# A change to a kernel

A Trainium2 kernel in raw Bass. Each change is traced through the code before it is run; then its result is given, and at the end why.

## The kernel

This version passes the check below. Parts that the changes do not touch are left out, as marked.

~~~python
import math
from contextlib import ExitStack
from itertools import chain
import concourse.bass as bass
from concourse import mybir
ALU = mybir.AluOpType
ACT = mybir.ActivationFunctionType
AX = mybir.AxisListType
F32 = mybir.dt.float32
I32 = mybir.dt.int32
BF16 = mybir.dt.bfloat16
SP, DVE, ACTE, PEE = mybir.EngineType.SP, mybir.EngineType.DVE, mybir.EngineType.Activation, mybir.EngineType.PE
F16 = mybir.dt.float16
P = 128
N_NODES = 3125
N_BINS = -(-N_NODES // P)
N_ROWS = N_BINS * P
FULL = N_NODES // P
LAST = N_NODES - FULL * P
D = 128
# ... lines 21 to 23 left out
TILES = 4
# ... lines 25 to 27 left out
UNROLL = 16
GROUP = 8
WIDE = 2 * GROUP
N_FULL = -(-N_EDGES // HALF)
N_MAIN = -(-N_EDGES // BLOCK)
N_EXTRA = N_BINS - 1
# ... lines 34 to 39 left out
N_REL, N_BASES = 16, 8
HID1, HID2 = 32, 64
IN_D = EDGE_D + HID1
# ... lines 43 to 52 left out
MIXED = IN_TURN = list(range(N_BLOCKS))
# ... lines 54 to 83 left out
class Chain:
    def __init__(self, eng, sem):
        self.eng, self.sem, self.n = eng, sem, 0
    def do(self, ins):
        self.n += 1
        ins.then_inc(self.sem, 1)
        self.eng.wait_ge(self.sem, self.n)
class Core:
# ... lines 92 to 102 left out
    def ps(self, name, shape=(P, 512)):
        return self.ctx.enter_context(self.nc.psum_tensor(f"{self.tag}_ps_{name}", list(shape), F32))
    def sem(self, name):
        self.taken.append(self.nc.alloc_semaphore(name=f"{self.tag}_s_{name}"))
        return self.taken[-1]
    def sems(self, name, n):
        return [self.sem(f"{name}{i}") for i in range(n)]
    def block(self):
        return self.ctx.enter_context(self.nc.Block())
def constants(nc, g):
    with Core(nc, "con") as c:
        s_c = c.sem("c")
# ... lines 115 to 163 left out
def block_tables(v, ch, g, sort, turn, bins_i, bins_f, starts):
    s_row, s_col, s_past, s_tab = turn
# ... lines 166 to 173 left out
    yield v.sem_inc(s_row, 1)
# ... lines 175 to 188 left out
def table_turns(pe, g, sort, turn):
    s_row, s_col, s_past, s_tab = turn
    pe.wait_ge(s_row, 1)
    pe.transpose(sort.p_total[0:N_BINS, P:2 * P], sort.blocks[:], g.ident[:]).then_inc(s_col, 1)
def table_sums(pe, g, sort, turn):
    s_row, s_col, s_past, s_tab = turn
    pe.wait_ge(s_past, 1)
    pe.matmul(sort.p_pos[:, 0:EXTRA], g.ones[0:N_BINS, :], sort.past[:], start=True, stop=True).then_inc(s_tab, 1)
def source_words(v, g, s_ord, s_res, s_src):
    def done(n):
        v.wait_ge(s_ord, n)
    v.tensor_tensor(g.X[:], g.X[:], g.H[:], ALU.add).then_inc(s_res, 1)
# ... lines 201 to 207 left out
        ins = v.tensor_single_scalar(p_i[:, bit:bit + 1], p_i[:, 0:1], bit, ALU.logical_shift_right)
# ... lines 209 to 261 left out
def relation_weights(v, g, s_in, s_wall):
    v.wait_ge(s_in, 32)
    per_base = g.coef[:].rearrange("p (r b) -> p r b", b=N_BASES)
    wide, n = [D, 4, D], 0
    for r in range(0, N_REL, 4):
        wall = g.wall[:, r:r + 4, :]
        for b in range(N_BASES):
            ge(v, s_wall, n)
            v.tensor_tensor(g.part[:] if b else wall, g.bases[:, b, :].unsqueeze(1).broadcast_to(wide),
                            per_base[:, r:r + 4, b:b + 1].broadcast_to(wide), ALU.mult).then_inc(s_wall, 1)
# ... lines 272 to 278 left out
def sort_rows(v, ch, here, there, width):
    size = 2
    while size <= width:
# ... lines 282 to 286 left out
        here, there = there, here
        step = half // 2
        while step:
# ... lines 290 to 292 left out
            here, there = there, here
# ... lines 294 to 296 left out
def exchange(v, s_ord, n, here, there, size, step, flip):
    ge(v, s_ord, n)
    if flip:
        a, b = (w.rearrange("p (n s) -> p n s", s=size) for w in (here, there))
        low, high, less, more = a[:, :, 0:step], a[:, :, size - 1:step - 1:-1], b[:, :, 0:step], b[:, :, step:size]
    else:
        a, b = (w.rearrange("p (n two s) -> p n two s", two=2, s=step) for w in (here, there))
        low, high, less, more = a[:, :, 0, :], a[:, :, 1, :], b[:, :, 0, :], b[:, :, 1, :]
    v.tensor_tensor(less, low, high, ALU.min)
    yield
    v.tensor_tensor(more, low, high, ALU.max).then_inc(s_ord, 1)
def ordered_rows(v, g, s_ord, n):
    here, there = g.words_in[:].bitcast(F32), g.words[:].bitcast(F32)
    size = 2
    while size <= WORDS:
        step = size // 2
        while step:
# ... lines 314 to 316 left out
            here, there, step = there, here, step // 2
# ... lines 318 to 323 left out
def merged_rows(v, g, s_mrg, s_swap):
    here, there = g.words[:].bitcast(F32), g.words_in[:].bitcast(F32)
# ... lines 326 to 328 left out
    for level in range(1, LEVELS + 1):
        for bit in range(level - 1, -1, -1):
# ... lines 331 to 341 left out
            v.scalar_tensor_tensor(there, here, own, turned, ALU.mult, ALU.min).then_inc(s_mrg, 1)
            n += 1
            here, there = there, here
        yield
        v.wait_ge(s_mrg, n)
        v.tensor_scalar(there, here, g.sign[:, 0:1], None, ALU.mult).then_inc(s_mrg, 1)
        n += 1
        here, there = there, here
        step = WORDS // 2
        while step:
# ... lines 352 to 355 left out
            here, there, step = there, here, step // 2
def swap_rows(sp, g, s_mrg, s_out, s_swap):
    here, there = g.words, g.words_in
    other = g.H[:].rearrange("p a f -> p (a f)")[:, 0:WORDS]
    n = 0
    for level in range(1, LEVELS + 1):
        for bit in range(level - 1, -1, -1):
# ... lines 363 to 366 left out
            here, there = there, here
        n += 1 + WORDS.bit_length() - 1
        if WORDS.bit_length() % 2:
            here, there = there, here
# ... lines 371 to 376 left out
def positions(v, ch, sort, pos_i, s_mm, s_pick, s_pos):
# ... lines 378 to 382 left out
    for a in range(N_BINS):
# ... lines 384 to 387 left out
        ins = v.scalar_tensor_tensor(sort.pick[:, a % PICKS, :], sort.rank[:], sort.base[0:SORT_P, a:a + 1],
                                     sort.in_bin[0], ALU.add, ALU.mult)
        ch.do(ins)
        v.sem_inc(s_pick, 1)
# ... lines 392 to 414 left out
def opening(nc, g, args, edges_dram, rec_d_dram):
    with Core(nc, "ord") as c:
# ... lines 417 to 439 left out
        ht, stage = c.sb("ht", [D, N_ROWS]), c.sb("stage", [P, N_BINS, HID1])
# ... lines 441 to 443 left out
        p_t, p_m = [c.ps(f"t{n}") for n in range(2)], [c.ps(f"m{n}") for n in range(3)]
        sort.p_before = p_t[0]
        s_dst, s_src, s_next, s_z, s_v, s_cnt, s_mm, s_flag, s_recs, s_out, s_emp, s_em, s_done, s_sc, s_id, s_vu, \
            s_w0, s_upick, s_upos, s_node, s_back, s_aims, s_tidy, s_put, s_slot, s_mean, s_std, s_rstd, s_h, s_t, \
            s_tc, s_m, s_mc, s_row, s_count, s_run = (
                c.sem(n) for n in
# ... lines 450 to 457 left out
        def _(sp):
# ... lines 459 to 465 left out
            sp.dma_start(g.X[0:LAST, FULL, :], args["x"][FULL * P:N_NODES, :]).then_inc(s_x[-1], 16)
# ... lines 467 to 484 left out
            for n in (3, len(groups) - 1):
                bins = slice(0 if n == 3 else 16, groups[n][-1] + 1)
                sp.wait_ge(s_mc, n + 1)
                sp.dma_start(table[:, bins, :], stage[:, bins, :]).then_inc(s_row, 16)
            sp.wait_ge(s_node, 16 * len(loads))
            sp.wait_ge(s_row, 32)
# ... lines 491 to 509 left out
        def _(act):
            act.wait_ge(s_dst, 16)
            act.copy(dst_f, dst_i[:]).then_inc(s_recs, 1)
            for n, bins in enumerate(chunks):
# ... lines 514 to 521 left out
                for a in bins:
                    ins = act.activation(g.TMP[:, a, :], g.X[:, a, :], ACT.Square, bias=g.mu[:, a:a + 1],
# ... lines 524 to 528 left out
            act.copy(recs[:, :, 0], src_i[:]).then_inc(s_recs, 1)
            act.wait_ge(s_rstd, 2)
            for n in range(len(groups) + 1):
                if n < len(groups):
                    for a in groups[n]:
                        ins = act.activation(g.H[:, a, :], g.X[:, a, :], ACT.Relu, bias=g.std[:, a:a + 1],
                                             scale=g.var[:, a:a + 1])
                    ins.then_inc(s_h, 1)
                if n:
                    bins = groups[n - 1]
                    act.wait_ge(s_t, n)
                    act.copy(ht[:, bins[0] * P:(bins[-1] + 1) * P],
                             p_t[(n - 1) % 2][:, 0:len(bins) * P]).then_inc(s_tc, 1)
        @block.vector
        def _(v):
            ch = Chain(v, s_v)
            v.memset(next_i[:], N_NODES).then_inc(s_z, 1)
            v.memset(g.X[:, FULL, :], 0.0).then_inc(s_z, 1)
# ... lines 547 to 552 left out
            for n, _ in enumerate(bin_counts(v, sort, s_count, 0)):
                if n == N_BINS - 6:
# ... lines 555 to 559 left out
                    ch.do(v.tensor_reduce(down[:], hot[:], AX.X, ALU.max))
# ... lines 561 to 566 left out
            v.sem_inc(s_cnt, 1)
            def keep_nodes(n):
                bins = groups[n]
                here, wide = slice(bins[0], bins[-1] + 1), [P, len(bins), IN_D]
                made = p_m[n % 3][:, 0:len(bins) * P].rearrange("p (a f) -> p a f", f=P)
                v.wait_ge(s_m, n + 1)
                v.tensor_copy(stage[:, here, :], made[:, :, 0:HID1])
                v.tensor_tensor(g.dst0[:, here, :], made[:, :, HID1:P],
                                g.bias0[:, HID1:P].unsqueeze(1).broadcast_to(wide), ALU.add).then_inc(s_mc, 1)
            v.wait_ge(s_w0, 80)
            v.wait_ge(s_mm, 1)
            for n, _ in enumerate(block_tables(v, ch, g, sort, turn, g.bin_d, bins_f, g.start)):
# ... lines 579 to 588 left out
            v.sem_inc(s_flag, 1)
            unsorted = v.value_load(g.unsorted[0:1, 0:1], min_val=0, max_val=1)
            with v.If(unsorted > 0):
# ... lines 592 to 594 left out
                v.sem_inc(s_done, 1)
                v.wait_ge(s_slot, 2)
                for n in range(2):
# ... lines 598 to 604 left out
                    v.sem_inc(s_tidy, 1)
# ... lines 606 to 609 left out
        def _(pe):
            def turn_nodes(n):
                pe.wait_ge(s_h, n + 1)
                if n >= 2:
                    pe.wait_ge(s_tc, n - 1)
                bins = groups[n]
                for a in bins:
                    mm = pe.transpose(p_t[n % 2][:, (a - bins[0]) * P:(a - bins[0] + 1) * P], g.H[:, a, :], g.ident[:])
                mm.then_inc(s_t, 1)
            def send_nodes(n):
                pe.wait_ge(s_tc, n + 1)
                if n >= 3:
                    pe.wait_ge(s_mc, n - 2)
                bins = groups[n]
                for a in bins:
                    mm = pe.matmul(p_m[n % 3][:, (a - bins[0]) * P:(a - bins[0] + 1) * P],
                                   ht[:, a * P:(a + 1) * P], g.w0[:], start=True, stop=True)
                mm.then_inc(s_m, 1)
# ... lines 628 to 645 left out
            with pe.If(unsorted > 0):
                pe.wait_ge(s_tc, len(groups))
# ... lines 648 to 651 left out
        def _(gp):
# ... lines 653 to 660 left out
            gp.memset(g.acc[:], 0.0)
# ... lines 662 to 681 left out
THREE = [range(a, min(a + 3, N_BINS)) for a in range(0, N_BINS, 3)]
def span(bins):
    return slice(bins[0], bins[-1] + 1)
class Norm:
    def __init__(self, nc, c, g, layer):
        self.g, self.layer = g, layer
        self.stats, self.mv = c.sb("stats", [P, N_BINS, 6]), c.sb("mv", [P, N_BINS, 2])
        self.eps = c.sb("eps", [P, 1])
        self.s_own, self.s_fin, self.s_var, self.s_std, self.s_rstd, self.s_h, self.s_shares = (
            c.sem(n) for n in "own fin var std rstd h shares".split())
    def begin(self, v):
        g = self.g
        self.ch = Chain(v, self.s_own)
        v.memset(self.eps[:], EPS)
        if self.layer > 1:
            self.heads = 4 if self.layer == 2 else 8
            self.f = D // self.heads
            self.den = g.den[:, :, 0:self.heads]
            sums = g.acc[:, :, 0:self.heads * (self.f + 1)].rearrange("p a (h f) -> p a h f", h=self.heads)
            self.sums, total = sums, sums[:, :, :, self.f]
# ... lines 702 to 730 stand in the diff
        self.ch.do(ins)
        for a in THREE[n]:
            ins = v.bn_aggr(self.mv[:, a, :], self.stats[:, a, :])
        ins.then_inc(self.s_var, 1)
    def deviation(self, act, n):
        act.wait_ge(self.s_var, n + 1)
        here = span(THREE[n])
        act.activation(self.g.std[:, here], self.mv[:, here, 1], ACT.Sqrt, bias=self.eps[:]).then_inc(self.s_std, 1)
    def scales(self, v, n):
        here = span(THREE[n])
        v.wait_ge(self.s_std, n + 1)
        self.ch.do(v.reciprocal(self.g.var[:, here], self.g.std[:, here]))
        v.scalar_tensor_tensor(self.g.mu[:, here], self.mv[:, here, 0], -1.0, self.g.var[:, here],
                               ALU.mult, ALU.mult).then_inc(self.s_rstd, 1)
    def apply(self, act, n):
        g = self.g
        act.wait_ge(self.s_rstd, n + 1)
# ... lines 748 to 757 stand in the diff
    for i, a in enumerate(THREE[n]):
        mm = pe.transpose(p_t[n % len(p_t)][:, i * P:(i + 1) * P], g.H[:, a, :], g.ident[:])
    mm.then_inc(s_t, 1)
def keep_three(act, ht, p_t, n, s_t, s_tc):
    bins = THREE[n]
    act.wait_ge(s_t, n + 1)
    act.copy(ht[:, bins[0] * P:(bins[-1] + 1) * P], p_t[n % len(p_t)][:, 0:len(bins) * P]).then_inc(s_tc, 1)
def attention_nodes(nc, g, layer, tables):
    heads = 4 if layer == 1 else 8
    f, wide = D // heads, D + 2 * heads
    with Core(nc, f"n{layer}") as c:
        norm = Norm(nc, c, g, layer)
        ht, w = c.sb("ht", [D, N_ROWS]), c.sb("w", [D, wide])
# ... lines 771 to 779 stand in the diff
            if layer == 2:
                v.wait_ge(s_w, 1)
            v.tensor_copy(w[:, 0:D], g.w1[:] if layer == 1 else p_w[:, 0:D]).then_inc(s_prod, 1)
            v.wait_ge(s_prod, 1)
            rows = g.a1 if layer == 1 else g.a2
            order = "p s (h f) -> p s h f" if layer == 1 else "p s (f h) -> p s h f"
            by_head = w[:, 0:D].rearrange("p (h f) -> p h f", h=heads)
            for side in range(2):
                ins = v.tensor_tensor(prod[:, side], by_head, rows[:].rearrange(order, h=heads)[:, side], ALU.mult)
            ins.then_inc(s_prod, 1)
# ... lines 790 to 801 stand in the diff
                if 0 <= n - 1 < len(THREE):
                    norm.apply(act, n - 1)
                if n < len(THREE):
                    norm.deviation(act, n)
                if 0 <= n - 2 < len(THREE):
                    keep_three(act, ht, p_t, n - 2, s_t, s_tc)
# ... lines 808 to 827 stand in the diff
                turn_three(pe, g, norm, p_t, n, s_tc, s_t)
                if n == 1:
                    pe.wait_ge(s_wc, 1)
                if n:
                    send(n - 1)
            send(len(THREE) - 1)
        @block.gpsimd
# ... lines 835 to 841 stand in the diff
                sp.wait_ge(s_one, 1)
            rows = tables.rearrange("(a n) f -> n a f", a=N_BINS)
# ... lines 844 to 849 stand in the diff
    return rec[:, o * TILES:(o + 1) * TILES, 1:2].bitcast(F32).broadcast_to([P, TILES, P])
def ge(eng, sem, value):
    if isinstance(value, int) and value <= 0:
        return
    eng.wait_ge(sem, value)
AT_ONCE = 4
def halves_of(nc, engine, table, order, most):
    held = {}
    def read(halves):
        return nc.values_load_multi_w_load_instructions(
            table[0:1, halves], [engine], min_val=0, max_val=most,
            skip_runtime_bounds_check_because="the table is clipped to this range where it is made")[1]
    def two(k):
        o = order[k]
        if o >= N_MAIN:
            return list(enumerate(read(slice(2 * o, 2 * o + 2))))
        at = o % AT_ONCE * 2
        if at == 0:
            held["main"] = read(slice(2 * o, 2 * (o + AT_ONCE)))
        return [(h, held["main"][at + h]) for h in real_halves(o)]
    return two
def starts_of(nc, engine, table):
    def two(o):
        e = 2 * (o - N_MAIN)
        return enumerate(nc.values_load_multi_w_load_instructions(
            table[0:1, e:e + 2], [engine], min_val=0, max_val=N_EDGES - P,
            skip_runtime_bounds_check_because="the table is clipped to this range where it is made")[1])
    return two
def tick(eng, sem):
    eng.sem_inc(sem, 1)
def gather_stage(gp, offsets, row, table, s_free, s_g, order, ready=None):
    def gather(k, q, b):
# ... lines 882 to 884 left out
        for t in real_tiles(order[k]):
            gp.indirect_dma_start(row[b][:, t, :], None, table,
# ... lines 887 to 890 left out
def last_halves(v, ch, g, c):
    ends, odd = g.ends, g.odd[:]
    own, more, at = c.sb("own", [P, N_BINS]), c.sb("more", [P, N_EXTRA]), c.sb("at", [P, N_EXTRA])
    v.tensor_copy(own[:, 0:1], ends[:, 0:1])
    ch.do(v.tensor_tensor(own[:, 1:N_BINS], ends[:, 1:N_BINS], ends[:, 0:N_EXTRA], ALU.subtract))
    ch.do(v.tensor_tensor(more[:], own[:, 1:N_BINS], own[:, 0:N_EXTRA], ALU.subtract))
    ch.do(v.tensor_tensor(more[:], more[:], odd, ALU.mult))
    ch.do(v.tensor_tensor(more[:], more[:], own[:, 0:N_EXTRA], ALU.add))
    v.tensor_single_scalar(g.seen[:], more[:], 0.0, ALU.is_gt)
# ... lines 900 to 902 left out
def edge_mlp(nc, g, args, edge_attr, edges_dram, rec_d_dram):
    with Core(nc, "mlp") as c:
        hot = [c.sb(f"hot{b}", [P, TILES, P]) for b in range(RING)]
        row = [c.sb(f"row{b}", [P, TILES, IN_D]) for b in range(UNROLL)]
# ... lines 907 to 915 left out
        p_row, p_h1, p_h2, p_sum = (c.ps(n) for n in "row h1 h2 sum".split())
        p_em, p_nm = (c.ps(n, (P, 2 * BLOCK))[:].rearrange("p (h f) -> p h f", h=2)[:, :, 0:HALF]
                      for n in ("em", "nm"))
        s_g, s_tick = c.sems("g", UNROLL), c.sem("tick")
        (s_init, s_hot, s_turn, s_turned, s_dst, s_h1, s_h1r, s_em, s_emr, s_h2, s_h2r, s_nm, s_nmr,
         s_sum, s_acc) = (c.sem(n) for n in
                          "init hot turn turned dst h1 h1r em emr h2 h2r nm nmr sum acc".split())
        s_e, s_r, s_aim = c.sems("e", UNROLL), c.sems("r", LAPS), c.sems("aim", UNROLL)
        s_x = c.sems("x", N_BLOCKS - N_MAIN)
        s_loc, s_hot_t, s_q, s_neg, s_ord, s_res, s_src = (
            c.sem(n) for n in "loc hot_t q neg ord res src".split())
        g.source = [g.H[0:SORT_P].rearrange("p a f -> p (a f)")[:, n * SORT_J:(n + 1) * SORT_J].bitcast(I32) for n in range(4)]
        block = c.block()
        src_rows = [r[:, :, EDGE_D:IN_D] for r in row]
# ... lines 930 to 941 left out
        def _(gp):
            gp.sem_inc(s_init, 1)
            unsorted = gp.value_load(g.unsorted[0:1, 0:1], min_val=0, max_val=1)
            gather = gather_stage(gp, source_of(g), src_rows, g.tab0, s_turn, s_g, MIXED, records(gp))
            def gather_edges(k, q, b):
                for t in real_tiles(MIXED[k]):
                    gp.indirect_dma_start(row[b][:, t, 0:EDGE_D], None, edge_attr,
# ... lines 949 to 956 left out
        def _(sp):
# ... lines 958 to 972 left out
            def load_run(k, q, b):
# ... lines 974 to 979 left out
                if o >= N_MAIN:
                    for h, start in starts(o):
                        sp.dma_start(row[b][:, h * HALF_TILES, 0:EDGE_D], edge_attr[bass.ds(start, P), :]).then_inc(s_e[b], 16)
                else:
                    for h in real_halves(o):
                        at, tiles = (2 * o + h) * HALF, slice(h * HALF_TILES, (h + 1) * HALF_TILES)
                        n = min(HALF, N_EDGES - at) // HALF_TILES
                        sp.dma_start(row[b][0:n, tiles, 0:EDGE_D],
# ... lines 988 to 1004 left out
            with sp.If(unsorted < 1):
                for n in range(AHEAD):
                    sp.sem_inc(s_r[n], 16)
# ... lines 1008 to 1012 left out
        def _(act):
            def turned(k, q, b):
                act.wait_ge(s_turn, k + 1)
                ge(act, s_h1, k - 1)
                wide = half_width(MIXED[k])
                act.copy(by_half(row_t[b % 2])[:, :, 0:wide], by_half(p_row)[0:IN_D, :, 0:wide]).then_inc(s_turned, 1)
            def h1_relu(k, q, b):
                act.wait_ge(s_h1, k + 1)
                ge(act, s_em, k - 1)
                wide = half_width(MIXED[k])
                act.activation(h1[b % 2][:, 0:wide], p_h1[0:2 * HID1, 0:wide], ACT.Relu).then_inc(s_h1r, 1)
            def em_relu(k, q, b):
                act.wait_ge(s_em, k + 1)
                ge(act, s_h2, k - 1)
                wide = half_width(MIXED[k])
                act.activation(by_half(em[b % 2])[:, :, 0:wide], p_em[:, :, 0:wide], ACT.Relu,
                               bias=g.be2[:]).then_inc(s_emr, 1)
            def h2_relu(k, q, b):
                act.wait_ge(s_h2, k + 1)
                ge(act, s_nm, k - 1)
                wide = half_width(MIXED[k])
                act.activation(h2[b % 2][:, 0:wide], p_h2[:, 0:wide], ACT.Relu).then_inc(s_h2r, 1)
            pipeline(act, [(1, turned), (3, h2_relu), (2, h1_relu), (2, em_relu)])
        @block.tensor
        def _(pe):
# ... lines 1038 to 1046 left out
            def sides(k):
                wide = half_width(MIXED[k])
                return [(n, slice(n * HALF, n * HALF + wide), p_h2[n * HID2:(n + 1) * HID2, 0:wide]) for n in range(2)]
            def firsts(k):
                wide = half_width(MIXED[k])
# ... lines 1052 to 1110 left out
        def _(v):
# ... lines 1112 to 1115 left out
            v.sem_inc(s_init, 1)
# ... lines 1117 to 1173 left out
def add_sum(nc, v, g, bin_of, p_sum, width, ring, s_sum, s_acc, s_tick):
    bins = halves_of(nc, DVE, bin_of, MIXED, N_BINS - 1)
    def fn(k, q, b):
        bank = p_sum if ring == 1 else p_sum[b % ring]
        tick(v, s_tick)
        both = bins(k)
        v.wait_ge(s_sum, k + 1)
        for h, a in both:
            ge(v, s_acc, 2 * k + h)
            there = g.acc[:, bass.ds(a, 1), 0:width]
            v.tensor_tensor(there, there, half_sum(bank, h, width).unsqueeze(1), ALU.add).then_inc(s_acc, 3 - len(both) if h == 0 else 1)
# ... lines 1185 to 1196 left out
HOTS = 8
# ... lines 1198 to 1201 left out
ORDER, REST = source_order(), list(range(EARLY, N_BLOCKS))
# ... lines 1203 to 1206 left out
def early_coefs(v, ch, g, one, prod, kind_i, kind, coef, s_in):
    word, most = g.word[:, 0:EARLY * TILES], EARLY * TILES // 2
    wide = [P, most, N_REL]
    one, prod = (x.rearrange("p (t r) -> p t r", r=N_REL) for x in (one, prod))
# ... lines 1211 to 1216 left out
        here = slice(n * most, (n + 1) * most)
# ... lines 1218 to 1222 left out
def relation(nc, g, args, tables, out):
    with Core(nc, "rel") as c:
        norm = Norm(nc, c, g, 3)
        ht = g.rec_d[:].rearrange("p a w -> p (a w)").bitcast(F32)[:, 0:N_ROWS]
        ring, banks = 3, 4
        stage = c.sb("stage", [P, ring, N_REL * D])
# ... lines 1229 to 1236 left out
        rows = c.sb("row", [P, UNROLL, TILES, D])
        row = [rows[:, b] for b in range(UNROLL)]
# ... lines 1239 to 1248 left out
        p_acc, p_x = c.ps("acc", (P, len(fours) * 4 * D)), c.ps("x")
        bank = [p_acc[:, n * 512:(n + 1) * 512] for n in range(len(fours))]
        p_m, p_t, sort.p_total, sort.p_pos = bank[0:banks], bank[4:5], bank[5], bank[6]
        s_v, s_t, s_tc, s_w, s_wc, s_m, s_mc, s_ma, s_cnt, s_in, s_row, s_node_i, s_early, s_tabs = (
            c.sem(n) for n in "v t tc w wc m mc ma cnt in row node_i early tabs".split())
        s_out, turn = c.sems("out", ring), c.sems("turn", 4)
        s_g, s_word = c.sems("g", UNROLL), c.sems("word", len(WORD_RUNS) + 1)
        s_ix, s_gap, s_hot, s_sum, s_node, s_loc, s_sums, s_o, s_chunk, s_turned, s_part, s_mix = (
            c.sem(n) for n in "ix gap hot sum node loc sums o chunk turned part mix".split())
# ... lines 1258 to 1263 left out
        def _(sp):
# ... lines 1265 to 1269 left out
            for a in range(N_BINS):
                if a in (1, 2, 4):
                    n = (1, 2, 4).index(a)
                    here = slice(THREE[3 * n][0], THREE[3 * n + 2][-1] + 1)
                    sp.wait_ge(norm.s_h, 3 * n + 3)
                    sp.dma_start(by_node[:, here, :], g.H[:, here, :]).then_inc(s_row, 16)
                ge(sp, s_mc, copies(True, a, 3))
                sp.wait_ge(s_ma, copies(False, a, 3))
                sp.dma_start(by_bin[a], stage[:, a % ring, :]).then_inc(s_out[a % ring], 16)
# ... lines 1279 to 1284 left out
            for n, bins in enumerate(fours):
                last = min(bins[-1] + 1, FULL)
                sp.wait_ge(s_sums, n + 1)
                if bins[0] < last:
                    sp.dma_start(out[bins[0] * P:last * P, :].rearrange("(a b) f -> b a f", b=P),
                                 g.X[:, bins[0]:last, :]).then_inc(s_o, 16)
            sp.dma_start(out[FULL * P:N_NODES, :], g.X[0:LAST, FULL, :]).then_inc(s_o, 16)
            sp.wait_ge(s_o, 16 * len(fours))
            sp.wait_ge(s_row, 48)
        @block.gpsimd
        def _(gp):
            norm.add_shares(gp)
            gp.wait_ge(s_node_i, 1)
            gp.wait_ge(s_row, 48)
            for o in range(EARLY):
                if o == 2 * each:
                    gp.wait_ge(s_t, len(THREE))
# ... lines 1302 to 1307 left out
            for r, o in enumerate(REST):
# ... lines 1309 to 1311 left out
                for t in real_tiles(o):
                    at = o * TILES + t
                    gp.indirect_dma_start(row[r % UNROLL][:, t, :], None, tables,
# ... lines 1315 to 1317 left out
        def _(act):
            def scaled(n):
                if n < len(THREE):
                    norm.deviation(act, n)
                if 0 < n <= len(THREE):
                    norm.apply(act, n - 1)
            for n in range(5):
                scaled(n)
                if n == 1:
                    keep_three(act, ht, p_t, 0, s_t, s_tc)
            for a in range(N_BINS):
                if a >= ring:
                    act.wait_ge(s_out[a % ring], 16 * (a // ring))
                for part in range(4):
                    if not by_vector(a, part):
                        act.wait_ge(s_m, banks * a + part + 1)
                        act.copy(stage[:, a % ring, part * 512:(part + 1) * 512], p_m[part]).then_inc(s_ma, 1)
                scaled(2 * a + 5)
                scaled(2 * a + 6)
                if a % 3 == 1 and a // 3 + 1 < len(THREE):
                    keep_three(act, ht, p_t, a // 3 + 1, s_t, s_tc)
# ... lines 1339 to 1353 left out
            def make_hot(k):
                act.wait_ge(s_gap, k + 1)
                there = hot[k % HOTS][:, tile_slice(ORDER[k]), :]
                act.activation(there, there, ACT.Relu, scale=-1.0, bias=1.0).then_inc(s_hot, 1)
# ... lines 1358 to 1363 left out
        def _(pe):
            pe.transpose(p_m[3][:, 0:D], g.w_self[:], g.ident[:]).then_inc(s_w, 1)
            pe.matmul(sort.p_total[:, 0:N_BINS], g.ones[0:SORT_P, :], g.counts[:], start=True, stop=True).then_inc(s_cnt, 1)
            turn_three(pe, g, norm, p_t, 0, s_tc, s_t)
            pe.wait_ge(s_wc, 1)
            def product(a, part):
                if a:
                    vector = by_vector(a - 1, part)
                    pe.wait_ge(s_mc if vector else s_ma, copies(vector, a - 1, part))
                pe.matmul(p_m[part], ht[:, a * P:(a + 1) * P],
                          g.wall[:, 4 * part:4 * part + 4, :].rearrange("i r o -> i (r o)"),
                          start=True, stop=True).then_inc(s_m, 1)
            for a in range(N_BINS):
                pe.wait_ge(s_tc, a // 3 + 1)
                for part in range(4):
                    product(a, part)
                if a % 3 == 1 and a // 3 + 1 < len(THREE):
                    turn_three(pe, g, norm, p_t, a // 3 + 1, s_tc, s_t)
# ... lines 1382 to 1385 left out
            pe.wait_ge(s_mc, copies(True, N_BINS - 1, 3))
            pe.wait_ge(s_ma, copies(False, N_BINS - 1, 3))
            pe.wait_ge(s_tabs, 1)
            for a in range(N_BINS):
                pe.matmul(p_acc[:, a * D:(a + 1) * D], ht[:, a * P:(a + 1) * P], g.w_self[:],
                          start=(a % 4 == 0), stop=True, skip_group_check=True)
            rest_bins, early_bins = (halves_of(nc, PEE, g.bin_s, ORDER, N_BINS - 1) for _ in range(2))
            def mm_sum(k):
# ... lines 1394 to 1399 left out
                else:
                    r = o - EARLY
                    pe.wait_ge(s_g[r % UNROLL], landed(REST, r))
                    here = row[r % UNROLL]
# ... lines 1404 to 1413 left out
                    ge(pe, s_part, (CHUNKS - 1) * e)
                    for t in range(TILES):
                        mm = pe.transpose(p_x[:, t * P:(t + 1) * P], early[e][:, t, :], g.ident[:])
                else:
                    t, side = divmod(i - 1, 2)
                    pe.wait_ge(s_turned, e + 1)
                    ge(pe, s_part, (CHUNKS - 1) * e + i - 1)
                    mm = pe.matmul(p_x[:], turned[:, e % 2, t * P:(t + 1) * P],
                                   bases[:, 4 * side:4 * side + 4, :].rearrange("i b o -> i (b o)"), start=True, stop=True)
                mm.then_inc(s_chunk, 1)
            for k in range(N_BLOCKS):
                mm_sum(k)
                if k == CHUNKS_AT:
                    pe.wait_ge(s_in, 32)
                    pe.wait_ge(s_mix, 1)
                if 0 <= k - CHUNKS_AT < CHUNKS * EARLY:
                    chunk(k - CHUNKS_AT)
        @block.vector
        def _(v):
            ch = Chain(v, s_v)
# ... lines 1434 to 1448 stand in the diff
            later = source_tables(v, ch, g, sort, turn, bins_f, s_cnt)
            for a in range(N_BINS):
                first = True
                for part in range(4):
                    if by_vector(a, part):
                        v.wait_ge(s_m, banks * a + part + 1)
                        if first and a >= ring:
                            v.wait_ge(s_out[a % ring], 16 * (a // ring))
                        first = False
                        v.tensor_copy(stage[:, a % ring, part * 512:(part + 1) * 512], p_m[part]).then_inc(s_mc, 1)
                        if a >= len(THREE) - 1:
                            next(later, None)
            for _ in later:
                pass
            v.sem_inc(s_tabs, 1)
            def decode(i):
                n = order[i]
                if n == len(runs):
                    v.wait_ge(s_word[-1], 16 * N_EXTRA)
# ... lines 1468 to 1477 left out
                wide = [P, halves.stop - halves.start, each]
                v.tensor_tensor(local[:, tiles].rearrange("p (h t) -> p h t", t=each),
                                number[:, tiles].rearrange("p (h t) -> p h t", t=each),
                                g.shift_s[:, halves].unsqueeze(2).broadcast_to(wide), ALU.add).then_inc(s_loc, 1)
            mixed = Chain(v, s_mix)
            mixed.n = 1
            def mix(n):
# ... lines 1485 to 1490 left out
                there = early[e][:, t, :]
                for j in range(4):
                    b = 4 * side + j
                    share, part = g.mixes[:, e * TILES + t, b:b + 1], p_x[:, j * D:(j + 1) * D]
                    if b == 0:
                        ins = v.tensor_scalar(there, part, share, None, ALU.mult)
                    else:
                        ins = v.scalar_tensor_tensor(there, part, share, there, ALU.mult, ALU.add)
# ... lines 1499 to 1505 left out
            v.sem_inc(s_mix, 1)
# ... lines 1507 to 1513 left out
            for bins in fours:
                here = span(bins)
                v.tensor_tensor(g.X[:, here, :], g.X[:, here, :], p_acc[:, bins[0] * D:(bins[-1] + 1) * D].rearrange(
# ... lines 1517 to 1523 left out
def softmax_sum(nc, g, args):
    H, f = 4, D // 4
    W = H * (f + 1)
# ... lines 1527 to 1529 left out
    with Core(nc, "gat") as c:
        rows = c.sb("row", [P, WIDE, TILES, ROW])
# ... lines 1532 to 1535 left out
        tgt = [c.sb(f"tgt{b}", [P, 2, 3 * H], BF16) for b in range(WIDE)]
        parts, rest = c.sb("parts", [P, N_BINS, 3, H], BF16), c.sb("rest", [P, N_BINS, H])
        s_split, s_term, s_twice, s_begun, s_least, s_old = (c.sem(n) for n in "split term twice begun least old".split())
        raw, low, score, less = (c.sb(n, [P, 2, TILES, GROUP, H]) for n in "raw low score less".split())
        local = c.sb("local", [P, 2, TILES, GROUP, H])
        lane = g.TMP[0:LANES].rearrange("p a f -> p (a f)")
# ... lines 1542 to 1548 left out
        p_t, p_wgt, p_fade = c.ps("t"), c.ps("wgt"), c.ps("fade")
# ... lines 1550 to 1552 left out
        p_sum = [c.ps(f"sum{b}") for b in range(2)]
        p_e, p_loc, p_back = c.ps("e"), c.ps("loc"), c.ps("back")
        s_g, s_aim, s_tick = c.sems("g", WIDE), c.sems("aim", RING), c.sem("tick")
        (s_init, s_hot_t, s_tgt, s_t, s_low, s_fifth, s_e, s_loc, s_lane, s_laned, s_run, s_top, s_back, s_less,
         s_wgt, s_msg, s_hot, s_sum, s_kept, s_most, s_arg, s_fade, s_part, s_scaled, s_mul, s_acc, s_gap, s_shown) = (
            c.sem(n) for n in ("init hot_t tgt t low fifth e loc lane laned run top back less wgt msg hot sum kept "
                               "most arg fade part scaled mul acc gap shown").split())
# ... lines 1560 to 1567 left out
        def at_end(fn):
            def stage(k, q, b):
                if b % GROUP == GROUP - 1:
                    fn(k, 2 * q + side(b), b, q)
            return stage
# ... lines 1573 to 1593 left out
        def _(act):
            act.wait_ge(s_init, 2)
            bins = halves_of(nc, ACTE, g.bin_d, IN_TURN, N_BINS - 1)
            def bring_tgt(k, q, b):
                ge(act, s_t, k - (WIDE - 1))
# ... lines 1599 to 1601 left out
                for h, a in bins(k):
                    ins = act.copy(tgt[b][:, h:h + 1, :], parts[:].rearrange("p a c h -> p a (c h)")[:, bass.ds(a, 1), :])
                ins.then_inc(s_tgt, 1)
            def bring_local(k, n, b, q):
# ... lines 1606 to 1608 left out
                act.copy(local[:, side(b)], here.unsqueeze(3).broadcast_to([P, TILES, GROUP, H])).then_inc(s_loc, 1)
# ... lines 1610 to 1612 left out
            def to_lanes(k, n, b, q):
                act.wait_ge(s_lane, n + 1)
                ge(act, s_top, n)
                act.copy(lane_loc, p_loc[0:LANES, :]).then_inc(s_laned, 1)
# ... lines 1617 to 1635 left out
            def keep_sum(k, q, b):
# ... lines 1637 to 1639 left out
                act.copy(sums[:, side(b), at:at + 2, :], p_sum[b % 2][:].rearrange("p (h w) -> p h w", h=2)[:, :, 0:ROW]).then_inc(s_kept, 1)
# ... lines 1641 to 1658 left out
        def _(pe):
            pe.wait_ge(s_init, 2)
            def take(k, q, b):
# ... lines 1662 to 1670 left out
                mm.then_inc(s_t, 1)
# ... lines 1672 to 1701 left out
        def _(v):
# ... lines 1703 to 1716 left out
            def add_terms(k, n, b, q):
# ... lines 1718 to 1724 left out
                v.wait_ge(s_t, k + 1)
                x = raw[:, side(b)]
                v.tensor_reduce(x.rearrange("p t i h -> p (t i) h"), p_t[:, 0:3 * LANES * TILES].rearrange(
                    "p (m c h) -> p m h c", c=3, h=H), AX.X, ALU.add).then_inc(s_part, 1)
# ... lines 1729 to 1756 left out
            def message(k, q, b):
                v.wait_ge(s_wgt, 2 * q + side(b) + 1)
                here, wide = tile_slice(k), [P, len(real_tiles(k)), H, f + 1]
# ... lines 1760 to 1806 left out
            def add(k, q, b):
# ... lines 1808 to 1811 left out
                for h, a in both:
# ... lines 1813 to 1815 left out
                    there = g.acc[:, bass.ds(a, 1), 0:W]
                    split = there.rearrange("p a (h f) -> p (a h) f", h=H)
# ... lines 1818 to 1821 left out
                    v.tensor_tensor(there, kept.unsqueeze(1), sums[:, side(b), i, 0:W].unsqueeze(1), ALU.add).then_inc(s_acc, last)
# ... lines 1823 to 1826 left out
    for bins in THREE:
        here = g.X[:, span(bins), :]
        yield v.tensor_tensor(here, here, g.bias2[:].unsqueeze(1).broadcast_to([P, len(bins), D]), ALU.add)
def attention_sum(nc, g, args):
    heads, f = 8, D // 8
    W, T = heads * (f + 1), heads
    with Core(nc, "att") as c:
        hot = [c.sb(f"hot{b}", [P, TILES, P]) for b in range(UNROLL)]
        row = [c.sb(f"row{b}", [P, TILES, heads, f + 1]) for b in range(UNROLL)]
        hot_t = [c.sb(f"hot_t{b}", [P, BLOCK]) for b in range(2)]
        tgt = [c.sb(f"tgt{b}", [P, 2, T]) for b in range(UNROLL)]
        val = [c.sb(f"val{b}", [P, TILES, heads]) for b in range(UNROLL)]
        p_hot = [c.ps(f"hot{b}") for b in range(2)]
        p_t = [c.ps(f"t{b}") for b in range(2)]
# ... lines 1841 to 1843 left out
        s_g, s_tick = c.sems("g", UNROLL), c.sem("tick")
        (s_hot, s_turn, s_turned, s_tgt, s_t, s_read, s_val, s_wgt, s_msg, s_sum, s_acc) = (
            c.sem(n) for n in "hot turn turned tgt t read val wgt msg sum acc".split())
        s_mrg, s_out, s_swap, s_iota, s_in, s_wall = (c.sem(n) for n in "mrg out swap iota in wall".split())
# ... lines 1848 to 1861 left out
        def _(act):
# ... lines 1863 to 1869 left out
            def turned(k, q, b):
                act.wait_ge(s_turn, k + 1)
                ge(act, s_t, k - 1)
                act.copy(hot_t[b % 2][:], p_hot[b % 2][:]).then_inc(s_turned, 1)
# ... lines 1874 to 1880 left out
        def _(pe):
# ... lines 1882 to 1887 left out
            def take(k, q, b):
# ... lines 1889 to 1894 left out
                mm.then_inc(s_t, 1)
# ... lines 1896 to 1905 left out
        def _(v):
# ... lines 1907 to 1912 left out
            def score(k, q, b):
                v.wait_ge(s_g[b], landed(MIXED, k))
                v.wait_ge(s_t, k + 1)
# ... lines 1916 to 1918 left out
                there = p_t[b % 2][:, 0:TILES * T].rearrange("p (t w) -> p t w", t=TILES)[:, here]
                v.tensor_tensor(x, row[b][:, here, :, f], there, ALU.add).then_inc(s_read, 1)
# ... lines 1921 to 1940 left out
        g.ident, g.ones, g.earlier = sb("ident", [P, P]), sb("ones", [P, P]), sb("earlier", [P, P])
# ... lines 1942 to 1958 left out
        g.X = sb("X", [P, N_BINS, D])
# ... lines 1960 to 1967 left out
        g.H, g.TMP = sb("H", [P, N_BINS, D]), sb("TMP", [P, N_BINS, D])
        g.mu, g.var, g.std = (sb(n, [P, N_BINS]) for n in ("mu", "var", "std"))
        g.acc = sb("acc", [P, N_BINS, 136])
        g.den, g.tgt = sb("den", [P, N_BINS, 8]), sb("tgt", [P, N_BINS, 8])
# ... lines 1972 to 2004 left out
~~~

## The check

Each version is built for the chip and then run in the instruction-level simulator with its race detector on. The run must end, and the outputs must be finite and agree with the reference within bounds. A version can fail by a data race, a semaphore race, a deadlock, NaN or inf, wrong values, a read of memory that it has not written, or a refusal by the build. The simulator fills memory that was never written with NaN and refuses most reads of bytes that still belong to an earlier tile.

## Change 1, to the kernel above

~~~diff
--- before.py
+++ after.py
@@ -702,29 +702,43 @@
             self.ch.do(v.scalar_tensor_tensor(self.den, total, 0.0, total, ALU.is_equal, ALU.add))
             self.ch.do(v.reciprocal(self.den, self.den))
     def residual(self, v, n):
-        g, ch, here = self.g, self.ch, span(THREE[n])
+        g, here = self.g, span(THREE[n])
         if self.layer == 1:
             for a in THREE[n]:
                 ins = v.scalar_tensor_tensor(g.X[:, a, :], g.bn2[:], g.acc[:, a, D:D + 1], g.X[:, a, :],
                                              ALU.mult, ALU.add)
-            ch.do(ins)
-            ch.do(v.tensor_tensor(g.X[:, here, :], g.X[:, here, :], g.acc[:, here, 0:D], ALU.add))
         else:
             for a in THREE[n]:
                 ins = v.tensor_tensor(g.TMP[:, a, :].rearrange("p (h f) -> p h f", h=self.heads),
                                       self.sums[:, a, :, 0:self.f],
                                       self.den[:, a, :].unsqueeze(2).broadcast_to([P, self.heads, self.f]), ALU.mult)
-            if self.layer == 3:
-                ins.then_inc(self.s_shares, 1)
-                return
-            ch.do(ins)
-            ch.do(v.tensor_tensor(g.X[:, here, :], g.X[:, here, :], g.TMP[:, here, :], ALU.add))
-        v.sem_inc(self.s_fin, 1)
+        ins.then_inc(self.s_shares, 1)
     def add_shares(self, gp):
+        g = self.g
         for n, bins in enumerate(THREE):
-            there = self.g.X[:, span(bins), :]
+            here = span(bins)
+            there, more = g.X[:, here, :], g.acc[:, here, 0:D] if self.layer == 1 else g.TMP[:, here, :]
             gp.wait_ge(self.s_shares, n + 1)
-            gp.tensor_tensor(there, there, self.g.TMP[:, span(bins), :], ALU.add).then_inc(self.s_fin, 1)
+            gp.tensor_tensor(there, there, more, ALU.add).then_inc(self.s_fin, 1)
+            if self.layer == 1:
+                gp.wait_ge(self.s_fin, n + 1)
+            if self.layer < 3:
+                gp.memset(g.acc[:, here, :], 0.0)
+    def walk(self, v, behind=None):
+        self.residual(v, 0)
+        for n in range(len(THREE)):
+            if n + 1 < len(THREE):
+                self.residual(v, n + 1)
+            v.wait_ge(self.s_fin, n + 1)
+            self.scan(v, n)
+            if n:
+                self.scales(v, n - 1)
+            if behind and n >= 4:
+                behind(n - 4)
+        self.scales(v, len(THREE) - 1)
+        if behind:
+            for n in range(len(THREE) - 4, len(THREE)):
+                behind(n)
     def scan(self, v, n):
         for a in THREE[n]:
             ins = v.bn_stats(self.stats[:, a, :], self.g.X[:, a, :])
@@ -748,10 +762,6 @@
         for a in THREE[n]:
             ins = act.activation(g.H[:, a, :], g.X[:, a, :], ACT.Relu, bias=g.mu[:, a:a + 1], scale=g.var[:, a:a + 1])
         ins.then_inc(self.s_h, 1)
-    def clear(self, gp):
-        for n, bins in enumerate(THREE):
-            gp.wait_ge(self.s_fin, n + 1)
-            gp.memset(self.g.acc[:, span(bins), :], 0.0)
 def turn_three(pe, g, norm, p_t, n, s_tc, s_t):
     pe.wait_ge(norm.s_h, n + 1)
     ge(pe, s_tc, n - len(p_t) + 1)
@@ -771,9 +781,9 @@
         prod = c.sb("prod", [D, 2, heads, f])
         whole = c.sb("stage", [P, N_BINS, tables.shape[-1]])
         stage = whole[:, :, 0:heads * (f + 1)].rearrange("p a (h f) -> p a h f", h=heads)
-        p_t, p_m, p_w = [c.ps(f"t{i}") for i in range(2)], [c.ps(f"m{i}") for i in range(2)], c.ps("w")
-        s_t, s_tc, s_w, s_wc, s_m, s_mc, s_row, s_one, s_prod = (
-            c.sem(n) for n in "t tc w wc m mc row one prod".split())
+        p_t, p_m, p_w = [c.ps(f"t{i}") for i in range(2)], [c.ps(f"m{i}") for i in range(3)], c.ps("w")
+        s_t, s_tc, s_w, s_wc, s_m, s_mc, s_scores, s_row, s_one, s_prod = (
+            c.sem(n) for n in "t tc w wc m mc scores row one prod".split())
         block = c.block()
         @block.vector
         def _(v):
@@ -790,12 +800,14 @@
             v.wait_ge(s_prod, 2)
             v.tensor_reduce(w[:, D:wide].rearrange("p (s h) -> p s h", s=2), prod[:], AX.X, ALU.add).then_inc(s_wc, 1)
             norm.begin(v)
-            for n in range(len(THREE)):
-                norm.residual(v, n)
-                if n:
-                    norm.scales(v, n - 1)
-                norm.scan(v, n)
-            norm.scales(v, len(THREE) - 1)
+            def keep_scores(m):
+                here = span(THREE[m])
+                v.wait_ge(s_mc, m + 1)
+                made = p_m[m % 3][:, 0:len(THREE[m]) * wide].rearrange("p (a w) -> p a w", w=wide)
+                v.tensor_copy(whole[:, here, heads * (f + 1):] if layer == 1 else stage[:, here, :, f],
+                              made[:, :, D:D + heads])
+                v.tensor_copy(g.tgt[:, here, 0:heads], made[:, :, D + heads:wide]).then_inc(s_scores, 1)
+            norm.walk(v, keep_scores)
         @block.scalar
         def _(act):
             for n in range(len(THREE) + 3):
@@ -808,20 +820,19 @@
                 if 0 <= n - 3:
                     m, here = n - 3, span(THREE[n - 3])
                     act.wait_ge(s_m, m + 1)
-                    made = p_m[m % 2][:, 0:len(THREE[m]) * wide].rearrange("p (a w) -> p a w", w=wide)
-                    act.copy(stage[:, here, :, 0:f], made[:, :, 0:D].rearrange("p a (h f) -> p a h f", h=heads))
-                    act.copy(whole[:, here, heads * (f + 1):] if layer == 1 else stage[:, here, :, f],
-                             made[:, :, D:D + heads])
-                    act.copy(g.tgt[:, here, 0:heads], made[:, :, D + heads:wide]).then_inc(s_mc, 1)
+                    made = p_m[m % 3][:, 0:len(THREE[m]) * wide].rearrange("p (a w) -> p a w", w=wide)
+                    act.copy(stage[:, here, :, 0:f], made[:, :, 0:D].rearrange("p a (h f) -> p a h f", h=heads)
+                             ).then_inc(s_mc, 1)
         @block.tensor
         def _(pe):
             if layer == 2:
                 pe.transpose(p_w[:, 0:D], g.w2[:], g.ident[:]).then_inc(s_w, 1)
             def send(n):
                 pe.wait_ge(s_tc, n + 1)
-                ge(pe, s_mc, n - 1)
+                ge(pe, s_mc, n - 2)
+                ge(pe, s_scores, n - 2)
                 for i, a in enumerate(THREE[n]):
-                    mm = pe.matmul(p_m[n % 2][:, i * wide:(i + 1) * wide], ht[:, a * P:(a + 1) * P], w[:],
+                    mm = pe.matmul(p_m[n % 3][:, i * wide:(i + 1) * wide], ht[:, a * P:(a + 1) * P], w[:],
                                    start=True, stop=True)
                 mm.then_inc(s_m, 1)
             for n in range(len(THREE)):
@@ -835,7 +846,7 @@
         def _(gp):
             if layer == 1:
                 gp.memset(stage[:, :, :, f], 1.0).then_inc(s_one, 1)
-            norm.clear(gp)
+            norm.add_shares(gp)
         @block.sync
         def _(sp):
             if layer == 1:
@@ -844,6 +855,7 @@
             for n in range(2, len(THREE), 3):
                 here = slice(THREE[n - 2][0], THREE[n][-1] + 1)
                 sp.wait_ge(s_mc, n + 1)
+                sp.wait_ge(s_scores, n + 1)
                 sp.dma_start(rows[:, here, :], whole[:, here, :]).then_inc(s_row, 16)
             sp.wait_ge(s_row, 48)
 def rec_f(rec, o):
@@ -1434,15 +1446,7 @@
             v.wait_ge(s_w, 1)
             v.tensor_copy(g.w_self[:], p_m[3][:, 0:D]).then_inc(s_wc, 1)
             norm.begin(v)
-            norm.residual(v, 0)
-            for n in range(len(THREE)):
-                if n + 1 < len(THREE):
-                    norm.residual(v, n + 1)
-                v.wait_ge(norm.s_fin, n + 1)
-                norm.scan(v, n)
-                if n:
-                    norm.scales(v, n - 1)
-            norm.scales(v, len(THREE) - 1)
+            norm.walk(v)
             v.wait_ge(s_word[0], 16)
             v.tensor_scalar(node_i[:], g.word[:, 0:EARLY * TILES], INDEX_BIT + 4, 0xFFF, ALU.logical_shift_right,
                             ALU.bitwise_and).then_inc(s_node_i, 1)
~~~

### Trace

1. Diff, hunk by hunk.
 - `residual`: no longer does the second add or increments `s_fin`; every layer ends in `ins.then_inc(self.s_shares, 1)`. Buffers X, TMP, acc.
 - `add_shares`: GpSimd adds acc (layer 1) or TMP (layers 2, 3) into X, increments `s_fin`, and clears acc for layers 1 and 2.
 - `walk`: new shared DVE loop with optional `behind`.
 - `clear` removed.
 - `attention_nodes`: `p_m` goes from 2 to 3 banks; new `s_scores`; `keep_scores` on DVE copies score columns; ACT keeps only the feature copy; PE waits on both; GpSimd calls `add_shares`; SP waits on `s_scores` too.
 - `relation`: inlined loop replaced by `norm.walk(v)`.

2. Sizes. N_BINS = ceil(3125/128) = 25, so THREE has 9 groups, the last with one bin. `wide` is 128+8 = 136 in layer 1 and 128+16 = 144 in layer 2; three bins take 408 or 432 fp32, under the 512 of a bank. PSUM: 2 (`p_t`) + 3 (`p_m`) + 1 (`p_w`) = 6 of 8 banks. `relation` alone takes 7 + 1 banks, so no bank is held for the whole kernel.

3. Layer 1, `residual` against `add_shares`. DVE writes X for three bins from `g.bn2`, `g.acc[:, a, D:D + 1]` and X, and the third carries the increment. Does one increment cover the earlier two? The Trainium skill describes VectorE's queue as strict FIFO, and an engine-attached update fires on completion, so the third's update follows the other two. For n = 0, GpSimd waits `s_shares` ≥ 1, adds `g.acc[:, 0:3, 0:D]`, sets `s_fin` to 1, waits for it, then clears acc bins 0 to 2. The clear overwrites what the add reads and also column D that DVE read. The add is closed by `gp.wait_ge(self.s_fin, n + 1)`, the DVE read by `s_shares`. The conditional binds only the second tuple member, so `there` is X and `more` is acc: the sum equals the old one. n = 4 (bins 12 to 14, values 5) and n = 8 (bin 24, values 9) behave alike.

4. Layer 2: can the memset destroy sums still to be read? DVE's product reads `self.sums` of the same bins and its third instruction carries `s_shares`, so reads of bins `here` are over. `residual(n + 1)` reads other bins. `begin` reads all of `total`, but both of its instructions on `self.den` go through `ch.do`, finished before `residual(0)`. GpSimd has no self-wait in this layer, but its add reads X and TMP and its memset writes acc, so the two share no bytes. Closed.

5. X after the add. DVE waits `v.wait_ge(self.s_fin, n + 1)` before `scan(v, n)`, which reads X. ACT's `apply` reads X after `s_rstd`, which DVE raises after that scan, so the GpSimd write precedes it through DVE. No later instruction in the phase writes those bins of X. GpSimd touches only SBUF (X, TMP, acc, stage), so its rule against PSUM is met, and fp32 `tensor_tensor` with strided rows of 136 is ordinary there.

6. `walk` order: scan now precedes `scales(n - 1)`. At n = 1 DVE does residual 2, waits `s_fin` 2, scan 1, then scales 0, which needs `s_std` 1 from ACT's deviation 0 at ACT trip 0. ACT trip 1 does apply 0 (`s_rstd` 1) then deviation 1 (`s_var` 2, already raised by scan 1). No cycle. The residual no longer goes through the chain; the chain's count is private to `scan`, `scales` and `begin`, all on DVE, so it stays consistent.

7. Does `behind` block DVE too early? At DVE n = 4, after scan 4 and scales 3, `keep_scores(0)` needs `s_mc` ≥ 1. ACT makes that at trip 3, having first done apply 2 (scales 2, DVE trip 3), deviation 3 (scan 3, done) and keep_three 1. PE's send 0 follows turn 1, which needs `s_h` 2 from apply 1, and `s_wc`, raised before the walk. All are behind DVE's position. Middle trip n = 6: `keep_scores(2)` needs ACT trip 5: apply 4 (scales 4, DVE trip 5), deviation 5 (scan 5). PE's send 2 needs `s_tc` 3 and no positive `s_scores` value. Closed.

8. Last trips. n = 8 gives `behind(4)`; then scales 8; then `behind` for 5, 6, 7, 8, so 0 to 8 occur once each. `keep_scores(5)` needs ACT trip 8, apply 7 and deviation 8, done; `keep_scores(6)` needs trip 9 with apply 8, and scales 8 comes before. PE's send 8 waits `s_mc` and `s_scores` ≥ 6, that is groups 0 to 5, and `keep_scores(5)` precedes `keep_scores(8)` on DVE. No deadlock.

9. Do ACT and DVE read one `p_m` bank at once? The Trainium skill says even two reads by different engines of one bank and quadrant collide. ACT waits `s_m` m+1, copies columns 0 to D, and increments `s_mc`; DVE's first line is `v.wait_ge(s_mc, m + 1)`, not a wait on `s_m`. So DVE reads after ACT has finished. ACT's later copies use another bank until group m+3.

10. Reuse by PE: send n writes `p_m[n % 3]`, last used by group n − 3. Waits `s_mc` ≥ n − 2 and `s_scores` ≥ n − 2 are exactly group n − 3 done. At n = 3 both need 1; for n = 0 to 2, `ge` skips nonpositive values and the banks are fresh. Each send's later groups with `start=True` in the bank clear only bits, and none accumulates over several matmuls.

11. Store. SP at n = 2, 5, 8 waits `s_mc` and `s_scores` ≥ 3, 6, 9, and `s_one` in layer 1. DVE's stage copy lacks an increment, but the following `g.tgt` copy carries `s_scores` on the same FIFO engine. Layer 1's score columns start at `heads * (f + 1)`, apart from the ones column that GpSimd sets; layer 2 writes column f of each head, apart from ACT's 0 to f. Copy shapes are [P, 3, heads] on both sides, and `[P, 1, heads]` for the last group. No stage byte is left unwritten.

12. Semaphores: `s_shares`, `s_scores` have DVE as sole incrementer, `s_fin` GpSimd, `s_mc` ACT, each stepping by one, and waits are thresholds; no competing producers. `s_shares` was already allocated for every layer, and `clear` has no printed caller left.

13. `relation`: `walk(v)` with `behind=None` repeats the removed statements in order; `self.layer < 3` excludes the memset, so layer 3's work is unchanged.

14. Weighing: the riskiest new access is DVE reading the score columns from the bank ACT also reads; `v.wait_ge(s_mc, m + 1)` closes it, with PE's `ge(pe, s_scores, n - 2)` for reuse. The acc clear is closed by `s_shares` and `s_fin`. No fault was found, so the forecast is a pass.

Verdict before the run: it passes the check (chance of passing: 92 in 100).

### Result

The version passed the check.

## Why change 1 passed

A near version failed with a data race:

~~~text
PsumBankConflict: PSUM bank conflict (core 0): Activation READ(n1_ps_m0) and the earlier DVE READ(n1_ps_m0) both use PSUM bank 2, partitions 0-31, and nothing orders them: the earlier instruction is DVE instruction #2771 and engine Activation is only synchronized with DVE instructions through #2769.
Prior Instruction I-42064 : DVE TensorCopy out=[dt.float32@tgt_set:[[200, 128], [8, 3], [1, 4]]] in=[dt.float32@n1_ps_m0_set+132:[[512, 128], [136, 3], [1, 4]]]  update:S[n1_s_scores]++1
[cut]
~~~

From that version to this one (the hunks that bear on the fault; 2 others are left out):

~~~diff
--- before.py
+++ after.py
@@ -803,6 +803,6 @@
             def keep_scores(m):
                 here = span(THREE[m])
-                v.wait_ge(s_m, m + 1)
-                made = p_m[m % 2][:, 0:len(THREE[m]) * wide].rearrange("p (a w) -> p a w", w=wide)
+                v.wait_ge(s_mc, m + 1)
+                made = p_m[m % 3][:, 0:len(THREE[m]) * wide].rearrange("p (a w) -> p a w", w=wide)
                 v.tensor_copy(whole[:, here, heads * (f + 1):] if layer == 1 else stage[:, here, :, f],
                               made[:, :, D:D + heads])
@@ -821,5 +821,5 @@
                     m, here = n - 3, span(THREE[n - 3])
                     act.wait_ge(s_m, m + 1)
-                    made = p_m[m % 2][:, 0:len(THREE[m]) * wide].rearrange("p (a w) -> p a w", w=wide)
+                    made = p_m[m % 3][:, 0:len(THREE[m]) * wide].rearrange("p (a w) -> p a w", w=wide)
                     act.copy(stage[:, here, :, 0:f], made[:, :, 0:D].rearrange("p a (h f) -> p a h f", h=heads)
                              ).then_inc(s_mc, 1)
@@ -830,8 +830,8 @@
             def send(n):
                 pe.wait_ge(s_tc, n + 1)
-                ge(pe, s_mc, n - 1)
-                ge(pe, s_scores, n - 1)
+                ge(pe, s_mc, n - 2)
+                ge(pe, s_scores, n - 2)
                 for i, a in enumerate(THREE[n]):
-                    mm = pe.matmul(p_m[n % 2][:, i * wide:(i + 1) * wide], ht[:, a * P:(a + 1) * P], w[:],
+                    mm = pe.matmul(p_m[n % 3][:, i * wide:(i + 1) * wide], ht[:, a * P:(a + 1) * P], w[:],
                                    start=True, stop=True)
                 mm.then_inc(s_m, 1)
~~~

The riskiest place is the `p_m` bank that two engines now read: ACT copies columns 0 to D and DVE copies the score columns after them. Disjoint columns do not help. The Trainium skill on PSUM says two engines on one bank and 32-partition quadrant collide, reads against reads included, and the message applies the same rule to "PSUM bank 2, partitions 0-31".

In this version `keep_scores` opens with `v.wait_ge(s_mc, m + 1)`, and ACT's only increment of `s_mc` sits on its copy out of that bank. DVE therefore reads after ACT has finished. Reuse is ordered too: `send` waits `s_mc` and `s_scores` at n - 2, so group n - 3 is done by both readers, and ACT reads group n only after `s_m`.

The near version had `v.wait_ge(s_m, m + 1)` while ACT also waited `act.wait_ge(s_m, m + 1)`. The matmul released both readers at once. The message names DVE #2771, the `tgt` copy at offset 132 (D + heads in layer 1), with Activation synchronized only through #2769. The Activation instruction is cut; likely it is the feature copy of the same group, since a later group's copy follows `s_scores` through PE. The third bank changes the distance between stages, not this order. Before the change ACT made all three copies itself.

On a chip. No chip run of this version is shown, and a pass in the simulator leaves that open.

The trace in hindsight. The forecast was right, and step 9 decided it: it stated the read-against-read rule and closed it with `v.wait_ge(s_mc, m + 1)`; step 10 closed reuse of the banks. Step 11's "No stage byte is left unwritten" and its equal copy shapes rest, for layer 1, on the table width `tables.shape[-1]`, which is not printed; the pass settles that doubt for the simulator. The pass also agrees with the deadlock walk of steps 7 and 8.

To carry over. When part of a PSUM evacuation moves from one engine to another, check that the two readers of the bank are ordered with each other and do not both start from the matmul's semaphore, even where their columns are disjoint.
